# A change to a kernel

A Trainium2 kernel in raw Bass. Each change is traced through the code before it is run; then its result is given, and at the end why.

## The inputs

From the reference program:

~~~python
kernel_name = 'mk_xattn_ffn_d1_seqx_r2_35db0b'
~~~

The reference program's inputs, by name, type and shape:

~~~text
x: float32 [8, 1024, 512]
ctx_1024: float32 [8, 64, 512]
L0_xattn_ln_l_w: float32 [512]
L0_xattn_ln_l_b: float32 [512]
L0_xattn_ln_c_w: float32 [512]
L0_xattn_ln_c_b: float32 [512]
L0_xattn_Wq: float32 [512, 1024]
L0_xattn_Wkv: float32 [512, 2048]
L0_xattn_Wo: float32 [1024, 512]
L0_xattn_bo: float32 [512]
L0_ffn_clip_x: float32 [1]
L0_ffn_clip_down: float32 [1]
L0_ffn_w_gate: float32 [1408, 512]
L0_ffn_w_up: float32 [1408, 512]
L0_ffn_w_down: float32 [512, 1408]
~~~

## The kernel

This version passes the check below. Parts that the changes do not touch are left out, as marked.

~~~python
import numpy as np
import concourse.bass as bass
import concourse.mybir as mybir
from contextlib import ExitStack
fp32 = mybir.dt.float32
fp16 = mybir.dt.float16
bf16 = mybir.dt.bfloat16
i32 = mybir.dt.int32
i8 = mybir.dt.int8
ALU = mybir.AluOpType
ACT = mybir.ActivationFunctionType
AX = mybir.AxisListType
# ... lines 13 to 18 left out
NG = NB * NTOK // GT
# ... lines 20 to 71 left out
def attention(nc, ctx, sem, keep, vectors, ctx_in, wq, wkv, wo, x_in, w_gate, w_up, w_down, kv_d, fold_d, x1_d, gate_up_q, down_q):
# ... lines 73 to 190 left out
    def row_beside(s, t):
        if s + 1 == NG:
            return None
        return {6: 0, 7: 1}.get(t) if s == 1 else {3: 0, 4: 1, 6: 2, 7: 3}.get(t)
# ... lines 195 to 1278 left out
def ffn(nc, ctx, sem, keep, gate_up_q, down_q, x1_d, h_d, out):
# ... lines 1280 to 1302 left out
    PAIRS = range(1, NG // 2 - 1)
    JOINT = tuple(range(0, FT, 2))
    NJ, NS = len(JOINT), FT - len(JOINT)
    ALL_J, ALL_S = NJ * len(PAIRS), NS * len(PAIRS)
# ... lines 1307 to 1450 left out
    def on_sync(sp):
# ... lines 1452 to 1513 left out
        for p in PAIRS:
            stored = [g for g in (2 * p, 2 * p + 1) if g < KEPT]
            turn(2 * p + 2)
            if p + 1 in PAIRS:
# ... lines 1518 to 1524 left out
            if p + 1 in PAIRS:
# ... lines 1526 to 1572 left out
    def on_gpsimd(pool):
# ... lines 1574 to 1604 left out
        for p in PAIRS:
# ... lines 1606 to 1615 left out
    def on_scalar(act):
# ... lines 1617 to 1621 left out
                act.wait_ge(j_hs_b, ALL_J)
            elif n == 2 * FT + 2:
                act.wait_ge(single_hs, 2 * ALL_S - 1)
            elif n == 2 * FT + 3:
                act.wait_ge(single_hs, 2 * ALL_S)
            else:
                wait(act, hs, n - 3)
            nc.scalar.activation(sg[:, n % 4], pg[n % 4][:], ACT.Silu, scale=gate_scale[:, n % FT:n % FT + 1]).then_inc(silus, 1)
        def normalise_row(g, t):
            k = 4 * g + t
            if t == 0:
                act.wait_ge(a_loaded[2 if g == 3 else g % 2], rows_loaded(g))
            nc.scalar.activation(ints_of(g)[:, t], rows_of(g)[:, t], ACT.Identity, scale=rowq[:, k:k + 1], bias=row_bias[:, k:k + 1]).then_inc(x_normed, 1)
        def single_silu(p, i, b):
            T = single(p, i)
            act.wait_ge(singles, 4 * T + 2 * b + 1)
            if T == 0:
                act.wait_ge(hs, 2 * FT - 1 + b)
            else:
                act.wait_ge(single_hs, 2 * T - 1 + b)
            nc.scalar.activation(sg[:, b], single_bank[(4 * T + 2 * b) % 3][:], ACT.Silu, scale=gate_scale[:, i:i + 1]).then_inc(single_silus, 1)
        def seed(p, i):
            K = joint(p, i)
            if K == 0:
                act.wait_ge(hs, 2 * FT - 3)
            else:
                act.wait_ge(joints_taken, taken_joint("silu_a", K - 1))
            act.wait_ge(joints, made_joint("first", K))
            nc.scalar.activation(seed_bank[:], joint_bank[K % 2][:], ACT.Copy).then_inc(joints_taken, 1)
        def keep_third(p, i):
            K = joint(p, i)
            act.wait_ge(joints, made_joint("third", K))
            wait(act, j_crossed, K - 1)
            wait(act, j_up_b, K - 1)
            nc.scalar.activation(r_kept_in(K), third_bank[:], ACT.Copy).then_inc(joints_taken, 1)
        def joint_silu_a(p, i):
            K = joint(p, i)
            act.wait_ge(joints, made_joint("gate_a", K))
            if K == 0:
                act.wait_ge(hs, 2 * FT - 3)
            else:
                act.wait_ge(j_hs_a, K)
            nc.scalar.activation(sg[:, 2], seed_bank[:], ACT.Silu, scale=gate_scale[:, i:i + 1]).then_inc(joints_taken, 1)
        def joint_silu_b(p, i):
            K = joint(p, i)
            act.wait_ge(joints, made_joint("gate_b", K))
            if K == 0:
                act.wait_ge(hs, 2 * FT - 2)
            else:
                act.wait_ge(j_hs_b, K)
            nc.scalar.activation(sg[:, 3], joint_bank[K % 2][:], ACT.Silu, scale=gate_scale[:, i:i + 1]).then_inc(joints_taken, 1)
        def keep_fourth(p, i):
            K = joint(p, i)
            act.wait_ge(joints, made_joint("fourth", K))
            wait(act, j_hs_b, K - 1)
            nc.scalar.activation(u_kept_in(K), joint_bank[K % 2][:], ACT.Copy).then_inc(joints_taken, 1)
        nc.scalar.activation(one[:, 11:12], magic[:, 1:2], ACT.Silu)
        act.wait_ge(x_turned0, DC)
        act.wait_ge(scales_ready, 1)
        for c in range(1, DC):
            nc.scalar.activation(first_ints(c), first_turned[c][:], ACT.Identity, scale=one[:, 3:4]).then_inc(x_scaled0, 1)
        act.wait_ge(scales_ready, 2)
        act.wait_ge(ones_set, 1)
        normalise_row(1, 0)
        normalise_row(1, 1)
        for n in range(2 * FT):
            silu(n)
            if n in (0, 1):
                normalise_row(1, n + 2)
            if n in (3, 4, 5, 6):
                normalise_row(2, n - 3)
            if n in (8, 9, 10, 11):
                normalise_row(3, n - 8)
            if n in (16, 17, 18, 19):
                normalise_row(4, n - 16)
        for p in PAIRS:
            for i in JOINT:
                seed(p, i)
                keep_third(p, i)
                if i > 0:
# ... lines 1702 to 1715 stand in the diff
            if n == 2 * FT:
                joint_silu_b(PAIRS[-1], JOINT[-1])
        act.wait_ge(scales_ready, 3)
        for q in range(NG):
            slot = h_slot(q)
            if q >= LATE:
                act.wait_ge(h_loaded[slot], h_loads(q))
            for m in range(FT):
                for tiles in (slice(0, 2), slice(2, TT)) if q == 0 and m == 0 else (slice(0, TT),):
                    nc.scalar.activation(hid8(slot)[:, m, tiles], by_tile(hid(slot)[:, m])[:, tiles], ACT.Identity, scale=hscale[:, m:m + 1]).then_inc(h_scaled, 1)
    def on_vector(dve):
        rows = keep.rows
        do_ = Counter(dve, step)
        do_.n = do[0]
        late = slice(NG * TT - TT, NG * TT)
        v, y, t4 = rvar[:, late], rowq[:, late], rtmp[:, late]
        def beside(ins):
            do_.n += 1
            ins.then_inc(step, 1)
            return do_.n
        dve.wait_ge(done["x1_seen"], NG)
        do_(nc.vector.tensor_scalar(v, rows[:, late, 1], EPS, None, ALU.add))
        seeded = beside(nc.vector.tensor_scalar(y.bitcast(i32), v.bitcast(i32), -0.5, float(0x5F3759DF), ALU.mult, ALU.add))
        dve.wait_ge(keep.row_known, TT)
        centred = beside(nc.vector.tensor_scalar(keep.ends[:], keep.ends[:], rows[:, NG * TT - 1, 0:1], None, ALU.subtract))
        dve.wait_ge(step, seeded)
        spread = beside(nc.vector.tensor_tensor(t4, v, y, ALU.mult))
        dve.wait_ge(step, centred)
        beside(nc.vector.tensor_reduce(far[:, NG * TT - 1:NG * TT], keep.ends[:], AX.X, ALU.max, apply_absolute_value=True))
        dve.wait_ge(step, spread)
        do_(nc.vector.tensor_tensor(t4, t4, y, ALU.mult))
        do_(nc.vector.scalar_tensor_tensor(t4, t4, -10.0 / 3.0, t4, ALU.add, ALU.mult))
        do_(nc.vector.scalar_tensor_tensor(y, t4, 5.0, y, ALU.add, ALU.mult))
        do_(nc.vector.tensor_tensor(t4, v, y, ALU.mult))
        do_(nc.vector.scalar_tensor_tensor(t4, t4, -0.5 * 0.375 ** 3, y, ALU.mult, ALU.mult))
        do_(nc.vector.scalar_tensor_tensor(y, t4, 1.5 * 0.375, y, ALU.add, ALU.mult))
        do_(nc.vector.scalar_tensor_tensor(keep.last_far[:, 0:TT], far[:, late], keep.clips[:, 0:1], y, ALU.mult, ALU.mult))
        nc.vector.tensor_reduce(one[:, 0:1], keep.last_far[:], AX.X, ALU.max).then_inc(range_in, 1)
        dve.wait_ge(range_all, 1)
        nc.vector.reciprocal(one[:, 3:4], one[:, 4:5]).then_inc(scales_ready, 1)
        dve.wait_ge(scales_ready, 1)
        for c in range(DC):
            if c == 0:
                dve.wait_ge(x_turned0, DC)
                do_(nc.vector.tensor_scalar(first_ints(c), first_turned[c][:], one[:, 3:4], None, ALU.mult))
            else:
                dve.wait_ge(x_scaled0, c)
            nc.vector.tensor_copy(xqT[:, 0, c], first_ints(c)).then_inc(x_kept0, 1)
        nc.vector.tensor_scalar(gate_scale[:], keep.row_scale[:, 0, :], one[:, 4:5], None, ALU.mult).then_inc(scales_ready, 1)
        do_(nc.vector.tensor_scalar(rowq[:], rowq[:], one[:, 3:4], None, ALU.mult))
        do_(nc.vector.scalar_tensor_tensor(row_bias[:], rows[:, :, 0], -1.0, rowq[:], ALU.mult, ALU.mult))
        nc.vector.memset(hmax[:], 0.0).then_inc(ones_set, 1)
        nc.vector.memset(ones[:], 1.0).then_inc(ones_set, 1)
        do_(nc.vector.tensor_scalar(hscale[:], keep.row_scale[:, 1, :], one[:, 4:5], None, ALU.mult))
        def round_x(g):
            dve.wait_ge(x_normed, TT * g)
            if g == 3:
                dve.wait_ge(x_turned[1], 64)
            elif g > 3:
                dve.wait_ge(x_turned[(g - 1) % 2], 64 * (g // 2))
            nc.vector.tensor_copy(xq_of(g), ints_of(g)).then_inc(x_rounded, 1)
        def sum_x(p, k):
            a, b, to = turned(2 * p), turned(2 * p + 1), tsum[:, p % 2]
            if k == 0:
                dve.wait_ge(x_turned[0], 64 * p)
                dve.wait_ge(x_turned[1], 64 * (p + 1))
                nc.vector.tensor_tensor(to[:, 2], b[:, 2:4], b[:, 0:2], ALU.subtract).then_inc(x_summed, 1)
            if k == 1:
                nc.vector.tensor_tensor(to[:, 0], b[:, 0:2], a[:, 0:2], ALU.subtract).then_inc(x_summed, 1)
            if k == 2:
                dve.wait_ge(x_summed, 4 * (p - 1) + 2)
                nc.vector.tensor_tensor(to[:, 1], b[:, 2:4], to[:, 0], ALU.subtract).then_inc(x_summed, 1)
            if k == 3:
                dve.wait_ge(x_summed, 4 * (p - 1) + 3)
                nc.vector.tensor_tensor(to[:, 3], a[:, 2:4], to[:, 1], ALU.subtract).then_inc(x_summed, 1)
        def hidden(s, i):
            n, g = FT * s + i, SEQ_GROUPS[s]
            dve.wait_ge(silus, n + 1)
            dve.wait_ge(ups, n + 1)
            nc.vector.tensor_tensor(hb[:, HOME[g], i], pu[n % 4][:], sg[:, n % 4], ALU.mult).then_inc(hs, 1)
# ... lines 1796 to 1803 left out
            room(g, i)
            dve.wait_ge(single_silus, 2 * T + 1 + b)
            dve.wait_ge(singles, 4 * T + 2 + 2 * b)
            nc.vector.tensor_tensor(hb[:, HOME[g], i], single_bank[(4 * T + 2 * b + 1) % 3][:], sg[:, b], ALU.mult).then_inc(single_hs, 1)
        def cross(p, i):
            K = joint(p, i)
            wait(dve, j_hs_a, K)
            dve.wait_ge(joints_taken, taken_joint("third", K))
            dve.wait_ge(joints, made_joint("second", K))
            nc.vector.tensor_tensor(cross_bank[:], joint_bank[K % 2][:], r_kept_in(K), ALU.add).then_inc(j_crossed, 1)
        def joint_hidden_a(p, i):
            K, g = joint(p, i), 2 * p
            room(g, i)
            dve.wait_ge(joints_taken, taken_joint("silu_a", K))
            dve.wait_ge(joints, made_joint("up_a", K))
            nc.vector.tensor_tensor(hb[:, HOME[g], i], cross_bank[:], sg[:, 2], ALU.mult).then_inc(j_hs_a, 1)
        def pair_reach(p, i):
            if i not in JOINT:
                dve.wait_ge(single_hs, 2 * single(p, i) + 2)
            else:
                dve.wait_ge(j_hs_a, joint(p, i) + 1)
                dve.wait_ge(j_hs_b, joint(p, i) + 1)
            step_ = HOME[2 * p + 1]
            nc.vector.tensor_reduce(hmax_p[:, p % 2, i:i + 1], hb[:, 0:step_ + 1:step_, i], AX.XY, ALU.max, apply_absolute_value=True).then_inc(pair_reaches, 1)
        def join_pair(p):
            dve.wait_ge(pair_reaches, FT * p)
            nc.vector.tensor_tensor(hmax[:], hmax[:], hmax_p[:, p % 2], ALU.max).then_inc(hmaxs, 1)
        for slot in range(4):
            dve.wait_ge(done["x1_stored"][slot], 16 * NG // 4)
        for c in range(DC):
            nc.vector.tensor_scalar(diag[:, c], keep.ident32[:], keep.down_scale[:, c:c + 1], None, ALU.mult).then_inc(ones_set, 1)
        def join_group(s):
            dve.wait_ge(reaches, FT * (s + 1))
            nc.vector.tensor_tensor(hmax[:], hmax[:], hmax_g[:, 0:FT], ALU.max).then_inc(hmaxs, 1)
        for i in range(FT):
            hidden(0, i)
            if i > 0:
                reach(0, i - 1)
            if i in (2, 6):
                round_x(1 + i // 6)
        reach(0, FT - 1)
        join_group(0)
        for i in range(FT - 2):
            hidden(1, i)
            if i > 0:
                reach(1, i - 1)
            if i == 1:
                round_x(3)
        for k in range(3):
            sum_x(1, k)
        hidden(1, 9)
        cross(1, 0)
        sum_x(1, 3)
        hidden(1, 10)
        reach(1, 8)
        for p in PAIRS:
            if p - 1 in PAIRS:
                pair_reach(p - 1, 7)
                single_hidden(p - 1, 9, 1)
                joint_hidden_a(p - 1, 10)
                pair_reach(p - 1, 6)
                cross(p, 0)
                pair_reach(p - 1, 9)
            single_hidden(p, 1, 0)
            joint_hidden_a(p, 0)
            round_x(2 * p + 2)
            if p - 1 in PAIRS:
                pair_reach(p - 1, 8)
            single_hidden(p, 1, 1)
            cross(p, 2)
            if p - 1 in PAIRS:
                pair_reach(p - 1, 10)
                join_pair(p - 1)
            else:
                reach(1, 9)
                reach(1, 10)
                join_group(1)
            single_hidden(p, 3, 0)
            joint_hidden_a(p, 2)
            pair_reach(p, 1)
# ... lines 1884 to 1891 stand in the diff
            single_hidden(p, 5, 1)
            cross(p, 6)
# ... lines 1894 to 1909 stand in the diff
        joint_hidden_a(PAIRS[-1], 10)
        pair_reach(PAIRS[-1], 6)
        for i in range(FT):
            hidden(2, i)
            if i == 0:
                pair_reach(PAIRS[-1], 9)
                pair_reach(PAIRS[-1], 8)
            else:
                reach(2, i - 1)
            if i == 1:
                pair_reach(PAIRS[-1], JOINT[-1])
            if i == 2:
                join_pair(PAIRS[-1])
        reach(2, FT - 1)
        join_group(2)
        def last_hidden(part, k):
            n, i = 4 * FT - 1, FT - 1
            dve.wait_ge(silus, n + 1)
            dve.wait_ge(ups, n + 1 + k)
            nc.vector.tensor_tensor(hb[:, HOME[last], i, part], pu[(n + k) % 4][:, part], sg[:, n % 4, part], ALU.mult).then_inc(hs, 1)
        def last_reach(part, k):
            dve.wait_ge(hs, 4 * FT + k)
            nc.vector.tensor_reduce(hmax_g[:, FT - 1 + k:FT + k], hb[:, HOME[last], FT - 1, part], AX.X, ALU.max, apply_absolute_value=True).then_inc(reaches, 1)
        def join(col, i, to):
            dve.wait_ge(reaches, 3 * FT + col + 1)
            dve.wait_ge(hmaxs, joined + 1 + col)
            return nc.vector.scalar_tensor_tensor(to, hmax_g[:, col:col + 1], hscale[:, i:i + 1], one[:, 8:9], ALU.mult, ALU.max)
        last, joined = NG - 1, 3 + len(PAIRS)
        dve.wait_ge(hmaxs, joined)
        for i in range(FT - 1):
            hidden(3, i)
            if i == 0:
                do_(nc.vector.tensor_tensor(hmax[:], hmax[:], hscale[:], ALU.mult))
                nc.vector.tensor_reduce(one[:, 8:9], hmax[:], AX.X, ALU.max).then_inc(hmaxs, 1)
            if i == 1:
                do_(nc.vector.reciprocal(one[:, 9:10], keep.clips[:, 1:2]))
                do_(nc.vector.tensor_scalar(clip_scale[:], hscale[:], one[:, 9:10], None, ALU.mult))
            reach(3, i)
            join(i, i, one[:, 8:9]).then_inc(hmaxs, 1)
        halves = (slice(0, GT // 2), slice(GT // 2, GT))
        last_hidden(halves[0], 0)
        last_reach(halves[0], 0)
        join(FT - 1, FT - 1, one[:, 8:9]).then_inc(hmaxs, 1)
        last_hidden(halves[1], 1)
        last_reach(halves[1], 1)
        join(FT, FT - 1, one[:, 1:2]).then_inc(range_in, 1)
        dve.wait_ge(range_all, 2)
        do_(nc.vector.reciprocal(one[:, 7:8], one[:, 5:6]))
        nc.vector.tensor_scalar(hscale[:], clip_scale[:], one[:, 7:8], None, ALU.mult).then_inc(scales_ready, 1)
        def round_h(q, n):
            m0, m1 = parts(q)[n]
            slot = h_slot(q)
            dve.wait_ge(h_scaled, scaled_by(q, m1))
            nc.vector.tensor_copy(hid16(slot)[:, m0:m1], hid8(slot)[:, m0:m1]).then_inc(h_rounded, 1)
        def scale_down(q, t):
            dve.wait_ge(downs, 4 * q + t + 1)
            wait(dve, added if t < 2 else added_too, 2 * (q - 1) + t % 2 + 1)
            nc.vector.tensor_tensor(sg[:, t], sums_of(q)[t][:], down[:], ALU.mult).then_inc(down_taken, 1)
        def add_rows(q, t):
            slot = r_slot(q)
            if t == 2:
                dve.wait_ge(r_loaded[slot], r_loads(q))
            dve.wait_ge(down_taken, 4 * q + t + 1)
            nc.vector.tensor_tensor(r_tile(slot, t), r_tile(slot, t), sg[:, t], ALU.add).then_inc(added_too, 1)
        for k, tiles in enumerate((slice(0, 2), slice(2, TT))):
            dve.wait_ge(h_scaled, k + 1)
            nc.vector.tensor_copy(hid16(h_slot(0))[:, 0, tiles], hid8(h_slot(0))[:, 0, tiles]).then_inc(h_rounded, 1)
        for n in range(1, FT):
            round_h(0, n)
            if n == 1:
                do_(nc.vector.tensor_tensor(one[:, 6:7], one[:, 5:6], keep.clips[:, 1:2], ALU.mult))
            if n == 2:
                dve.wait_ge(d_spread, 1)
                do_(nc.vector.tensor_scalar(down[:], pg[0][:], one[:, 6:7], None, ALU.mult))
        for n in range(len(parts(1))):
            round_h(1, n)
            if n in (1, 3):
                scale_down(0, n // 2)
        scale_down(0, 2)
        scale_down(0, 3)
# ... lines 1990 to 2007 left out
    def on_tensor(pe):
# ... lines 2009 to 2128 left out
        for p in PAIRS:
            pe.wait_ge(x_turned[1], 64 * (p + 1))
            for i in JOINT:
# ... lines 2132 to 2148 left out
                else:
                    single_product(p, i - 1, 3)
                    if p + 1 in PAIRS:
# ... lines 2152 to 2154 left out
        for s in (2, 3):
            for i in range(FT):
                up(s, i)
                if s == 2 and i == 0:
                    joint_close(PAIRS[-1], JOINT[-1])
# ... lines 2160 to 2286 left out
~~~

## The check

Each version is built for the chip and then run in the instruction-level simulator with its race detector on. The run must end, and the outputs must be finite and agree with the reference within bounds. A version can fail by a data race, a semaphore race, a deadlock, NaN or inf, wrong values, a read of memory that it has not written, or a refusal by the build. The simulator fills memory that was never written with NaN and refuses most reads of bytes that still belong to an earlier tile.

## Change 1, to the kernel above

~~~diff
--- before.py
+++ after.py
@@ -1702,14 +1702,19 @@
                     single_silu(p, i - 1, 1)
                 if joint(p, i) > 0:
                     joint_silu_b(p if i > 0 else p - 1, i - 2 if i > 0 else JOINT[-1])
-                g, t = {2: (2 * p + 3, 0), 4: (2 * p + 3, 2), 6: (2 * p + 4, 0), 8: (2 * p + 4, 2)}.get(i, (NG, 0))
-                if g < NG:
-                    normalise_row(g, t)
+                if p == 1:
+                    early, late = {2: (2 * p + 3, 0), 4: (2 * p + 3, 2)}, {2: (2 * p + 3, 1), 4: (2 * p + 3, 3)}
+                else:
+                    early, late = {2: (2 * p + 3, 1), 4: (2 * p + 3, 3)}, {0: (2 * p + 3, 0), 2: (2 * p + 3, 2)}
+                early.update({6: (2 * p + 4, 0), 8: (2 * p + 4, 2)})
+                late.update({6: (2 * p + 4, 1), 8: (2 * p + 4, 3)})
+                if i in early and p + 1 in PAIRS:
+                    normalise_row(*early[i])
                 joint_silu_a(p, i)
                 if i < JOINT[-1]:
                     single_silu(p, i + 1, 0)
-                if g < NG:
-                    normalise_row(g, t + 1)
+                if i in late and p + 1 in PAIRS:
+                    normalise_row(*late[i])
                 keep_fourth(p, i)
         for n in range(2 * FT, 4 * FT):
             silu(n)
@@ -1884,8 +1889,11 @@
             pair_reach(p, 0)
             single_hidden(p, 3, 1)
             cross(p, 4)
+            if p > 1:
+                round_x(2 * p + 3)
             pair_reach(p, 3)
-            round_x(2 * p + 3)
+            if p == 1:
+                round_x(2 * p + 3)
             single_hidden(p, 5, 0)
             joint_hidden_a(p, 4)
             pair_reach(p, 2)
@@ -1894,16 +1902,18 @@
             pair_reach(p, 5)
             single_hidden(p, 7, 0)
             joint_hidden_a(p, 6)
+            pair_reach(p, 4)
             if p + 1 in PAIRS:
-                for k in range(3):
-                    sum_x(p + 1, k)
+                sum_x(p + 1, 0)
+                sum_x(p + 1, 1)
             single_hidden(p, 7, 1)
             cross(p, 8)
             if p + 1 in PAIRS:
-                sum_x(p + 1, 3)
+                sum_x(p + 1, 2)
             single_hidden(p, 9, 0)
             joint_hidden_a(p, 8)
-            pair_reach(p, 4)
+            if p + 1 in PAIRS:
+                sum_x(p + 1, 3)
             cross(p, 10)
         pair_reach(PAIRS[-1], 7)
         single_hidden(PAIRS[-1], 9, 1)
~~~

### Trace

1. Hunks in order.
 - Scalar queue, pair loop: the table `{2: (2 * p + 3, 0), 4: (2 * p + 3, 2), 6: (2 * p + 4, 0), 8: (2 * p + 4, 2)}` with guard `g < NG` becomes two tables, `early` and `late`, with guard `p + 1 in PAIRS`. It touches `ints_of`, `rows_of`, `a_loaded`, and the increments of `x_normed`.
 - Vector queue, pair loop: `round_x(2 * p + 3)` moves ahead of `pair_reach(p, 3)` for p > 1 and keeps its place for p == 1. It touches `xq_of`, `x_normed`, `x_turned`, `x_rounded`.
 - Vector queue, later in the pair loop: `pair_reach(p, 4)` moves up, and the four `sum_x(p + 1, k)` are spread out. It touches `hmax_p`, `pair_reaches`, `tsum`, `x_summed`, `j_hs_a`, `j_hs_b`.

2. Constants. `hidden(1, 9)`, `hidden(1, 10)` and `reach(1, 9)`, `reach(1, 10)` close group 1 with `join_group(1)`, which waits for FT reaches per group, so FT = 11 and `JOINT` is 0, 2, 4, 6, 8, 10. `normalise_row` uses `k = 4 * g + t`, four rows a group, and `round_x` waits `x_normed` at `TT * g`. `rows_loaded` and the value of NG stand in left-out lines; the counts below are kept in NG, with NG = 8 (PAIRS = 1, 2) as an example.

3. Order of rows inside a pair, p == 1. At i = 2: early (5, 0), late (5, 1). At i = 4: (5, 2), (5, 3). At i = 6: (6, 0), (6, 1). At i = 8: (6, 2), (6, 3). This is the old order exactly. For a middle p such as 2 in a longer PAIRS: i = 0 late (7, 0); i = 2 early (7, 1), late (7, 2); i = 4 early (7, 3); then (8, 0) to (8, 3). Row t = 0 still comes first in its group, so the `a_loaded` wait in `if t == 0:` stands ahead of t = 1, 2, 3 on the same in-order queue. Each of these pairs gives 8 increments of `x_normed`. The order is sound for those pairs.

4. Does the new guard keep the same set of rows? For p + 1 in PAIRS, both groups 2p + 3 and 2p + 4 are below NG: with p at most NG/2 - 3, 2p + 4 is at most NG - 2. Same set there. For the last pair, p = NG/2 - 2: the old code tested each group on its own. 2p + 3 = NG - 1 is below NG, so its four rows ran at i = 2 and 4; 2p + 4 = NG did not run. The new guard `p + 1 in PAIRS` is false for the last pair, so neither group runs. For NG = 8 and p = 2, rows (7, 0) to (7, 3) are issued by nothing in the new pair loop.

5. Is group NG - 1 normalised anywhere else? Before the pair loop the scalar queue runs `normalise_row(1, 0)`, `(1, 1)`, then in `for n in range(2 * FT)`: n = 0, 1 give (1, 2), (1, 3); n = 3..6 give group 2; n = 8..11 give group 3; n = 16..19 give group 4. That is 16 rows. After the loop, `for n in range(2 * FT, 4 * FT)` holds only `silu(n)` and one `joint_silu_b`. The vector and other printed code increments no `x_normed`.

6. Totals. Let P = NG/2 - 2 pairs. Old: 16 + 8(P - 1) + 4 = 4NG - 4 = 4(NG - 1). New: 16 + 8(P - 1) = 4NG - 8 = 4(NG - 2). With NG = 8: old 28, new 24. The old total equals exactly what group NG - 1 demands, so the counted calls had no spare increments to fall back on.

7. Who waits for the missing four? In the vector queue's pair loop `round_x(2 * p + 3)` is still called in every pair: `if p > 1:` before `pair_reach(p, 3)`, or `if p == 1:` after it. Neither has a `p + 1 in PAIRS` guard. For the last pair g = 2p + 3 = NG - 1, and `dve.wait_ge(x_normed, TT * g)` asks for 4(NG - 1). With NG = 8 it asks for 28 while the semaphore ends at 24. The vector queue stops there for good: `single_hidden(p, 5, 0)` and all that follows are never issued.

8. Could the scalar queue get past and supply more later? It has no further `normalise_row`. It also stalls: `joint_silu_a` for later joints waits on `j_hs_a`, which only the vector queue's `joint_hidden_a` raises. With a single pair, p = 1 is itself last and the same wait (20 against 16) is unmet. The finding therefore does not hang on the exact NG.

9. Moved `round_x` itself for middle pairs: its waits on `x_normed` and on `x_turned[(g - 1) % 2]` travel with it, since they are inside the function. The rows of group 2p + 3 end at i = 4 early, before `joint_silu_a(p, 4)`, and the round now precedes `joint_hidden_a(p, 4)`, so no cycle arises from that order there.

10. `pair_reach(p, 4)` earlier: it waits `j_hs_a` and `j_hs_b` at joint(p, 4) + 1. `joint_hidden_a(p, 4)` was issued before it. The scalar queue issues `joint_silu_b` for joint 4 at i = 6 ahead of `joint_silu_a(p, 6)`, which `joint_hidden_a(p, 6)` already needed. The producer of `j_hs_b` is in left-out lines; the printed order shows no cycle.

11. `sum_x` spread: k keeps its order 0, 1, 2, 3 and the waits at 4(p - 1) + 2 and + 3 lie inside the function, so each read of `to[:, 0]` and `to[:, 1]` follows its producer's completion. The Trainium skill names a semaphore among the things that remove a stale same-engine read after write on VectorE, and it is there. Closed.

12. Weighing. The unmet wait in step 7 is certain on every schedule: four increments are removed by the guard while the unconditional wait stays. No data can be read wrongly past it, because the vector queue never passes it. The forecast is a hang at `round_x(NG - 1)` in the last pair.

Verdict before the run: it deadlocks (chance of passing: 3 in 100).

### Result

The version deadlocked.

~~~text
DeadlockException: Deadlock detected!
simulate(): machine quiescent with 22 timeline(s) still parked — deadlock:
  Core 0: DVE is stuck at I-8328 (EventSemaphore, just before kernel.py:1781): x_normed (Sem232) is 56 and must be >= 60. Everything found on this core that adds to it has run; ACT I-4449 (Activation, kernel.py:1634) is the last in program order.
  Core 0: PE is stuck at I-16421 (Matmult
~~~

## Trying a fix

Steps 4 to 7 found this: the guard `p + 1 in PAIRS` drops the last group's four rows. DVE's numbers, `x_normed` 56 against 60, are 4(NG - 2) and 4(NG - 1) with NG = 16, so `round_x(15)` waits. Both guards must test the row's group against NG.

~~~diff
--- before.py
+++ after.py
@@ -1709,10 +1709,10 @@
                 early.update({6: (2 * p + 4, 0), 8: (2 * p + 4, 2)})
                 late.update({6: (2 * p + 4, 1), 8: (2 * p + 4, 3)})
-                if i in early and p + 1 in PAIRS:
+                if i in early and early[i][0] < NG:
                     normalise_row(*early[i])
                 joint_silu_a(p, i)
                 if i < JOINT[-1]:
                     single_silu(p, i + 1, 0)
-                if i in late and p + 1 in PAIRS:
+                if i in late and late[i][0] < NG:
                     normalise_row(*late[i])
                 keep_fourth(p, i)
~~~

The last pair then issues (15, 0) to (15, 3), giving 16 + 40 + 4 = 60 increments, while group 16 stays out. Row (15, 3) precedes `joint_silu_a(p, 4)`, so `round_x(15)` can precede `joint_hidden_a(p, 4)`. The remaining risk is the earlier `a_loaded` wait at i = 0, whose loads stand in left-out lines and may be issued differently in the last pair; the middle pairs already passed that order. Chance of passing: 85 in 100.

The patched version passed the check.

The pass confirms that the last group's four rows were all that the wait lacked, and the doubt about the earlier `a_loaded` wait in the last pair did not come true under the check; the patched version was not run on a chip. The patch cures the fault and gives up no part of the change. The last pair keeps the new early order. Setting only that pair back to the old row order, with the same group test, was another possible place; it was not tried.

## Why change 1 failed

A wait for a count needs increments that add up to its threshold; the rule comes from the code's own `wait_ge`. Before the change `g < NG` tested each group on its own and so let group NG - 1 through in the last pair. No later instruction raises the semaphore, so a chip would hang too; the Trainium skill's page on debugging hangs lists unsatisfiable semaphore waits as a usual cause.

The trace in hindsight. Steps 4 to 7 decided it, and they hold. Their example used NG = 8, but the formulas of step 6 were kept in NG and carry over to the real value. Step 10 rested partly on left-out lines, since it leaves the producer of `j_hs_b` unnamed. The moves of `round_x`, `pair_reach` and `sum_x` in steps 9 to 11 stay in the patched version, which passes the check, so no second fault was met there.

To carry over. When a guard on producing calls is rewritten in a loop, evaluate old and new guards for the last trip and compare the total increments with each consumer's threshold, above all where the consumer's own call carries no matching guard.
